# A change to a kernel

A Trainium2 kernel in raw Bass. Each change is traced through the code before it is run; then its result is given, and at the end why.

## The inputs

From the reference program:

~~~python
kernel_name = 'mk_cond_resid_d1_seqx_r4_b29770'
_drawn_inputs = setup_inputs
def setup_inputs(seed: int=0):
    np.random.seed(seed)
    _w = jnp.asarray
    def _rec_inputs():
        import jax
        import jax.numpy as jnp
        _rk = jax.random.key(seed)
        x = -0.000125 + 0.9999 * jax.random.normal(jax.random.fold_in(_rk, 1), (8, 256, 256), jnp.float32)
        _lenS = 256 - jax.random.randint(jax.random.fold_in(_rk, 7), (8,), 0, max(1, 256 // 4) + 1, jnp.int32)
        _lenS2 = 256 - jax.random.randint(jax.random.fold_in(_rk, 8), (8,), 0, max(1, 256 // 4) + 1, jnp.int32)
        cond_1024 = -0.00493535 + 1.00056 * jax.random.normal(jax.random.fold_in(_rk, 11), (8, 256), jnp.float32)
        return (x, cond_1024)
    x, cond_1024 = _rec_inputs()
    def _L0_cond_setup():
        import jax, jax.numpy as jnp
        import numpy as np
        def _lstm(x, h0, Wx, Wh, b):
            H = h0.shape[1]
            xW = jnp.einsum('ntd,dk->ntk', x, Wx) + b
            c0 = jnp.zeros_like(h0)
            def step(carry, xw_t):
                prev_h, prev_c = carry
                a = xw_t + prev_h @ Wh
                i = jax.nn.sigmoid(a[:, :H])
                f = jax.nn.sigmoid(a[:, H:2 * H])
                o = jax.nn.sigmoid(a[:, 2 * H:3 * H])
                g = jnp.tanh(a[:, 3 * H:])
                next_c = f * prev_c + i * g
                next_h = o * jnp.tanh(next_c)
                return ((next_h, next_c), next_h)
            _, hs = jax.lax.scan(step, (h0, c0), jnp.swapaxes(xW, 0, 1))
            return jnp.swapaxes(hs, 0, 1)
        key = jax.random.key(seed)
        k_x, k_h0, k_wx, k_wh = jax.random.split(key, 4)
        N, T, D, H = (64, 128, 256, 256)
        x = jax.random.normal(k_x, (N, T, D), dtype=jnp.float32)
        h0 = jax.random.normal(k_h0, (N, H), dtype=jnp.float32)
        Wx = jax.random.normal(k_wx, (D, 4 * H), dtype=jnp.float32) / jnp.sqrt(jnp.float32(D))
        Wh = jax.random.normal(k_wh, (H, 4 * H), dtype=jnp.float32) / jnp.sqrt(jnp.float32(H))
        b = jnp.zeros((4 * H,), dtype=jnp.float32)
        return {'x': x, 'h0': h0, 'Wx': Wx, 'Wh': Wh, 'b': b}
    _L0_cond_all = _L0_cond_setup()
    _L0_cond_in = {k: v for k, v in _L0_cond_all.items() if k in ('Wx', 'Wh', 'b')}
    del _L0_cond_all
    return {'x': x, 'cond_1024': cond_1024, 'L0_cond_Wx': _L0_cond_in['Wx'], 'L0_cond_Wh': _L0_cond_in['Wh'], 'L0_cond_b': _L0_cond_in['b']}
def setup_inputs(seed=0):
    import zlib
    import numpy as np
    out = dict(_drawn_inputs(seed))
    spreads = {'L0_cond_b': (0.0, 0.1)}
    factors = {'cond_1024': 4.727}
    for name, (base, spread) in spreads.items():
        noise = np.random.default_rng([zlib.crc32(name.encode()), seed]).standard_normal(out[name].shape)
        drawn = base * np.exp(spread * noise) if base else spread * noise
        out[name] = jnp.asarray(drawn.astype(out[name].dtype))
    for name, factor in factors.items():
        out[name] = (out[name] * factor).astype(out[name].dtype)
    return out
~~~

## The kernel

This version passes the check below.

~~~python
from contextlib import ExitStack
import concourse.bass as bass
from concourse import mybir
F32 = mybir.dt.float32
ALU = mybir.AluOpType
ACT = mybir.ActivationFunctionType
def lstm_residual_kernel(nc, x, cond, Wx, Wh, b, out):
    N, T, D = x.shape
    HID = cond.shape[1]
    P = 128
    U = 32
    NJ = P // U
    NC = HID // P
    NM = 4 * NC
    I, F, O, G = range(4)
    BLOCK = P // N
    NBLK = T // BLOCK
    BODY = 4
    NBODY = T // BODY
    QUAD = BODY * N
    PER = BLOCK // BODY
    W = QUAD
    LEAD = 2
    FIRST = BLOCK + LEAD
    BANKS = 6
    STEP = 2 * BANKS * N
    assert D == HID and NC == 2 and T % BLOCK == 0
    PLACE = {(F, 0): 0, (I, 0): 2, (G, 0): 3, (F, 1): 4, (I, 1): 6, (G, 1): 7, (O, 0): 8, (O, 1): 10}
    GAIN = {I: 1.0, F: 1.0, O: 1.0, G: 2.0}
    H_AT = NC * P
    H0_AT = NC * FIRST * N
    B_AT = H0_AT + NC * N
    x_steps = x.rearrange("n t d -> t n d")
    out_steps = out.rearrange("n t d -> t n d")
    with ExitStack() as ctx:
        def sb(name, shape, dt=F32):
            return ctx.enter_context(nc.sbuf_tensor(name, shape, dt))
        def pb(name):
            return ctx.enter_context(nc.psum_tensor(name, [P, 512], F32))
        def sem(name):
            return ctx.enter_context(nc.semaphore(name))
        wx = sb("wx", [P, NC, 4 * HID])
        wh = sb("wh", [P, NC, 4 * HID])
        wx_piece = [sb(f"wx_piece{s}", [P, P]) for s in range(BODY)]
        b_in = sb("b_in", [NM, P])
        bias = sb("bias", [P, NM])
        ident = sb("ident", [P, P])
        cond_in = sb("cond_in", [N, HID])
        x_first = sb("x_first", [P, D])
        x_lead = sb("x_lead", [LEAD * N, D])
        x_rows = sb("x_rows", [P, D])
        xT_first = sb("xT_first", [P, NC, FIRST * N])
        x_quad = sb("x_quad", [QUAD, D])
        xT = sb("xT", [P, NC, P])
        xT_next = sb("xT_next", [P, NC, P])
        signal = sb("signal", [1, T])
        xproj_first = sb("xproj_first", [P, FIRST, STEP])
        xproj = [sb(f"xproj{i}", [P, BLOCK, STEP]) for i in range(2)]
        y = sb("y", [QUAD, NBODY, D])
        h = sb("h", [P, NC, BODY, N])
        f_gate = sb("f_gate", [P, NC, N])
        o_gate = sb("o_gate", [P, NC, N])
        scan = sb("scan", [P, NC, 2, 3 * N])
        states = sb("states", [P, NC, 3 * N])
        tanh_c = sb("tanh_c", [P, NC, N])
        gates_ps = ctx.enter_context(nc.psum_tensor("gates_ps", [P, BANKS, 512], F32))
        proj_ps = pb("proj_ps")
        turn_ps = pb("turn_ps")
        def preact(t, bank, count):
            at = N * ((t - 1) % BODY)
            return gates_ps[:, bank, 0:2 * W].rearrange("p (g w) -> p g w", w=W)[:, 0:count, at:at + N]
        def scan_by(c):
            return scan[:, c, 0, :].rearrange("p (n e) -> p e n", e=3)
        def scan_add(c):
            return scan[:, c, 1, :].rearrange("p (n e) -> p e n", e=3)
        def i_and_g(c):
            flat = scan[:, c, :, :].rearrange("p k e -> p (k e)")
            return flat[:, 2:2 + 2 * (3 * N - 2)].rearrange("p (g e) -> p g e", g=2)[:, :, 0:3 * N - 2:3]
        def c_of(c):
            return states[:, c, :].rearrange("p (n e) -> p e n", e=3)[:, 2, :]
        def projected(t):
            if t < FIRST:
                return xproj_first[:, t, :]
            return xproj[(t - LEAD) // BLOCK % 2][:, (t - LEAD) % BLOCK, :]
        first_ps = [proj_ps, *(gates_ps[:, i, :] for i in range(BANKS)), turn_ps]
        FIRST_ORDER = (NM - 1, *range(NM - 1))
        BY_DVE, BY_ACT = FIRST_ORDER[0:NC * 2], FIRST_ORDER[NC * 2:NM]
        wx_loaded = [sem(f"wx_loaded{c}") for c in range(NC)]
        wh_loaded = sem("wh_loaded")
        b_loaded = sem("b_loaded")
        cond_loaded = sem("cond_loaded")
        x_first_loaded = sem("x_first_loaded")
        x_rows_loaded = sem("x_rows_loaded")
        x_quad_loaded = sem("x_quad_loaded")
        y_loaded = [sem(f"y_loaded{i}") for i in range(4)]
        piece_loaded = [sem(f"piece_loaded{s}") for s in range(BODY)]
        y_stored = sem("y_stored")
        ident_set = sem("ident_set")
        zeros_set = sem("zeros_set")
        bias_set = sem("bias_set")
        pads_set = sem("pads_set")
        wh_scaled = sem("wh_scaled")
        x_turned = sem("x_turned")
        xT_first_set = sem("xT_first_set")
        x_copied = sem("x_copied")
        piece_go = sem("piece_go")
        piece_done = sem("piece_done")
        xproj_ready = sem("xproj_ready")
        seeded = sem("seeded")
        f_done = [sem(f"f_done{c}") for c in range(NC)]
        ig_done = [sem(f"ig_done{c}") for c in range(NC)]
        o_done = [sem(f"o_done{c}") for c in range(NC)]
        f_ready = [sem(f"f_ready{c}") for c in range(NC)]
        scan_ready = [sem(f"scan_ready{c}") for c in range(NC)]
        c_ready = [sem(f"c_ready{c}") for c in range(NC)]
        factors_ready = [sem(f"factors_ready{c}") for c in range(NC)]
        h_ready = [sem(f"h_ready{c}") for c in range(NC)]
        h_turned = sem("h_turned")
        y_ready = sem("y_ready")
        block = ctx.enter_context(nc.Block())
        @block.sync
        def _(sp):
            def load_quad(g):
                t0 = FIRST + BLOCK + BODY * g
                t0, t1 = (t0, min(t0 + BODY, T)) if t0 < T else (T - BODY, T)
                sp.dma_start(x_quad[0:(t1 - t0) * N, :], x_steps[t0:t1]).then_inc(x_quad_loaded, 16)
            def load_y(w):
                sp.dma_start(y[:, w, :], x_steps[BODY * w:BODY * (w + 1)]).then_inc(y_loaded[w % 4], 16)
            def store_y(w):
                sp.wait_ge(y_ready, w + 1)
                sp.dma_start(out_steps[BODY * w:BODY * (w + 1)], y[:, w, :]).then_inc(y_stored, 16)
            def load_piece(i):
                m, c = divmod(i % (NM * NC), NC)
                sp.dma_start(wx_piece[i % BODY][:, :], Wx[P * c:P * (c + 1), P * m:P * (m + 1)]
                             ).then_inc(piece_loaded[i % BODY], 16)
            sp.dma_start(x_first[:, :], x_steps[0:BLOCK]).then_inc(x_first_loaded, 16)
            sp.dma_start(x_lead[:, :], x_steps[BLOCK:FIRST]).then_inc(x_first_loaded, 16)
            sp.dma_start(wx[:, 0, :], Wx[0:P, :]).then_inc(wx_loaded[0], 16)
            sp.dma_start(x_rows[:, :], x_steps[FIRST:FIRST + BLOCK]).then_inc(x_rows_loaded, 16)
            sp.dma_start(wh[:, 0, :], Wh[0:P, :]).then_inc(wh_loaded, 16)
            for i in range(BODY):
                load_piece(i)
            load_quad(0)
            load_y(0)
            load_y(1)
            for w in range(NBODY):
                for s in range(BODY):
                    t = BODY * w + s
                    if t + BODY < T:
                        sp.wait_ge(piece_done, NM + t + 1)
                        load_piece(t + BODY)
                    if s == 0 and w + 2 < NBODY:
                        load_y(w + 2)
                    if s == 2 and w > 0:
                        store_y(w - 1)
                    if s == 2 and w + 1 < NBODY:
                        sp.wait_ge(x_turned, w + 3)
                        load_quad(w + 1)
            store_y(NBODY - 1)
            sp.wait_ge(y_stored, 16 * NBODY)
        @block.gpsimd
        def _(pool):
            nc.gpsimd.memset(ident[:, :], 0.0).then_inc(ident_set, 1)
            pool.wait_ge(ident_set, 1)
            nc.gpsimd.affine_select(out=ident[:, :], in_=ident[:, :], compare_op=ALU.not_equal, fill=1.0,
                                    base=0, pattern=[[-1, P]], channel_multiplier=1).then_inc(ident_set, 1)
            for tile in (xproj_first, *xproj):
                nc.gpsimd.memset(tile[:, :, :], 0.0).then_inc(pads_set, 1)
            for w in range(NBODY):
                for s in range(BODY):
                    t = BODY * w + s
                    if s == 2:
                        pool.wait_ge(x_quad_loaded, 16 * (w + 1))
                        if w > 0:
                            pool.wait_ge(y_ready, w)
                    if t % NC == 0:
                        pool.wait_ge(xproj_ready, BLOCK + t)
                    pool.wait_ge(piece_loaded[s], 16 * (w + 1))
                    if t % BLOCK == 0:
                        pool.wait_ge(x_copied, t + 1)
                    if t % BLOCK == 0 and t > 0:
                        pool.wait_ge(piece_done, NM + t)
                        nc.gpsimd.tensor_copy(xT[:, :, :], xT_next[:, :, :]).then_inc(piece_go, 1)
                    else:
                        nc.gpsimd.memset(signal[:, t:t + 1], 0.0).then_inc(piece_go, 1)
        @block.scalar
        def _(act):
            act.dma_start(b_in[:, :], b.rearrange("(m p) -> m p", p=P)).then_inc(b_loaded, 16)
            act.dma_start(cond_in[:, :], cond[:, :]).then_inc(cond_loaded, 16)
            act.dma_start(wx[:, 1, :], Wx[P:2 * P, :]).then_inc(wx_loaded[1], 16)
            act.dma_start(wh[:, 1, :], Wh[P:2 * P, :]).then_inc(wh_loaded, 16)
            def seed(t, banks):
                if t == 0:
                    act.wait_ge(xproj_ready, BLOCK)
                elif t >= FIRST and (t - LEAD) % BLOCK == 0:
                    act.wait_ge(xproj_ready, BLOCK * ((t - LEAD) // BLOCK + 1))
                at = N * ((t - 1) % BODY)
                places = projected(t).rearrange("p (r g n) -> p r g n", g=2, n=N)
                return nc.scalar.copy(gates_ps[:, banks, 0:2 * W].rearrange("p r (g w) -> p r g w", w=W)[:, :, :, at:at + N],
                                      places[:, banks, :, :])
            def copy_quad(w):
                act.wait_ge(x_turned, w + 3)
                nc.scalar.copy(xT_next[:, :, QUAD * (w % PER):QUAD * (w % PER + 1)],
                               turn_ps[:, 0:NC * QUAD].rearrange("p (c r) -> p c r", c=NC)).then_inc(x_copied, BODY)
            early, late = slice(0, 3), slice(3, BANKS)
            def forget(t, c):
                act.wait_ge(f_done[c], t + 1)
                nc.scalar.activation(f_gate[:, c:c + 1, :], preact(t, 2 * c, 1), ACT.Sigmoid).then_inc(f_ready[c], 1)
            def enter(t, c):
                act.wait_ge(ig_done[c], t + 1)
                nc.scalar.activation(i_and_g(c), preact(t, 2 * c + 1, 2), ACT.Sigmoid).then_inc(scan_ready[c], 1)
            def output(t, c):
                act.wait_ge(o_done[c], t + 1)
                return nc.scalar.activation(o_gate[:, c:c + 1, :], preact(t, 4 + c, 1), ACT.Sigmoid)
            def cell(t, c):
                act.wait_ge(c_ready[c], t + 1)
                return nc.scalar.activation(tanh_c[:, c, :], c_of(c), ACT.Tanh)
            act.wait_ge(zeros_set, 1)
            nc.scalar.activation(o_gate[:, :, :], states[:, :, 0:N], ACT.Sigmoid)
            act.wait_ge(bias_set, 2)
            act.wait_ge(pads_set, 3)
            for m in BY_ACT:
                q, c = divmod(m, NC)
                at = N * PLACE[q, c]
                act.wait_ge(piece_done, FIRST_ORDER.index(m) + 1)
                nc.scalar.activation(xproj_first[:, :, at:at + N],
                                     first_ps[m][:, 0:FIRST * N].rearrange("p (t n) -> p t n", n=N), ACT.Identity,
                                     bias=bias[:, m:m + 1], scale=GAIN[q]).then_inc(xproj_ready, NC)
            seed(0, early)
            seed(0, late).then_inc(seeded, 1)
            for t in range(T):
                if t % BODY == BODY - 1:
                    copy_quad(t // BODY)
                forget(t, 0)
                enter(t, 0)
                forget(t, 1)
                if t + 1 < T:
                    seed(t + 1, early)
                enter(t, 1)
                cell(t, 0)
                output(t, 0).then_inc(factors_ready[0], 1)
                output(t, 1)
                cell(t, 1).then_inc(factors_ready[1], 1)
                if t + 1 < T:
                    seed(t + 1, late).then_inc(seeded, 1)
        @block.vector
        def _(dve):
            def copy_proj(count, m, to, steps, ps, start):
                q, c = divmod(m, NC)
                at = N * PLACE[q, c]
                dve.wait_ge(piece_done, count)
                return nc.vector.tensor_scalar(to[:, 0:steps, at:at + N],
                                               ps[:, start * N:(start + steps) * N].rearrange("p (t n) -> p t n", n=N),
                                               GAIN[q], bias[:, m:m + 1], ALU.mult, ALU.add)
            def add_x(w):
                dve.wait_ge(y_loaded[w % 4], 16 * (w // 4 + 1))
                dve.wait_ge(h_turned, NC * (w + 2))
                nc.vector.tensor_tensor(y[:, w, :], turn_ps[0:QUAD, H_AT:H_AT + D], y[:, w, :], ALU.add).then_inc(y_ready, 1)
            def step(t):
                def keep(c):
                    dve.wait_ge(f_ready[c], t + 1)
                    nc.vector.tensor_tensor(scan_add(c)[:, 2, :], f_gate[:, c, :], c_of(c), ALU.mult).then_inc(scan_ready[c], 1)
                def new_c(c):
                    dve.wait_ge(scan_ready[c], 2 * (t + 1))
                    nc.vector.tensor_tensor_scan(states[:, c, :], scan[:, c, 0, :], scan[:, c, 1, :], 0.0, ALU.mult, ALU.add
                                                 ).then_inc(c_ready[c], 1)
                def hidden(c):
                    dve.wait_ge(factors_ready[c], t + 1)
                    if t % BODY == 0:
                        dve.wait_ge(h_turned, NC * (t // BODY) + c + 1)
                    nc.vector.tensor_tensor(h[:, c, t % BODY, :], o_gate[:, c, :], tanh_c[:, c, :], ALU.mult
                                            ).then_inc(h_ready[c], 1)
                keep(0)
                new_c(0)
                keep(1)
                new_c(1)
                hidden(0)
                hidden(1)
            nc.vector.memset(states[:, :, :], 0.0).then_inc(zeros_set, 1)
            for c in range(NC):
                nc.vector.memset(scan_by(c)[:, 0, :], 0.0).then_inc(zeros_set, 1)
                nc.vector.memset(scan_by(c)[:, 1, :], 2.0).then_inc(zeros_set, 1)
                nc.vector.memset(scan_add(c)[:, 1, :], -1.0).then_inc(zeros_set, 1)
            nc.vector.memset(h[:, :, 0:BODY - 1, :], 0.0).then_inc(zeros_set, 1)
            dve.wait_ge(x_turned, 1)
            nc.vector.tensor_copy(xT_first[:, :, :].rearrange("p c r -> p (c r)"), turn_ps[:, 0:H0_AT]
                                  ).then_inc(xT_first_set, 1)
            nc.vector.tensor_scalar(bias[:, 0:NC * G], turn_ps[:, B_AT:B_AT + NC * G], GAIN[I], None, ALU.mult
                                    ).then_inc(bias_set, 1)
            nc.vector.tensor_scalar(bias[:, NC * G:NM], turn_ps[:, B_AT + NC * G:B_AT + NM], GAIN[G], None, ALU.mult
                                    ).then_inc(bias_set, 1)
            for c in range(NC):
                nc.vector.tensor_scalar(h[:, c, BODY - 1, :], turn_ps[:, H0_AT + N * c:H0_AT + N * (c + 1)], 1.0, None,
                                        ALU.mult).then_inc(h_ready[c], 1)
            dve.wait_ge(x_turned, 2)
            nc.vector.tensor_copy(xT[:, :, :].rearrange("p c r -> p (c r)"), turn_ps[:, H_AT:H_AT + NC * P]
                                  ).then_inc(x_copied, 1)
            dve.wait_ge(bias_set, 2)
            dve.wait_ge(zeros_set, 8)
            dve.wait_ge(pads_set, 3)
            for m in BY_DVE:
                copy_proj(FIRST_ORDER.index(m) + 1, m, xproj_first, FIRST, first_ps[m], 0).then_inc(xproj_ready, NC)
            dve.wait_ge(wh_loaded, 16 * NC)
            nc.vector.tensor_scalar(wh[:, :, G * HID:4 * HID], wh[:, :, G * HID:4 * HID], 2.0, None, ALU.mult
                                    ).then_inc(wh_scaled, 1)
            for k in range(NBLK):
                for s in range(BLOCK):
                    step(BLOCK * k + s)
                    if s % NC == NC - 1:
                        m = s // NC
                        copy_proj(NM + BLOCK * k + s + 1, m, xproj[(k + 1) % 2], BLOCK, proj_ps, 0).then_inc(xproj_ready, NC)
                    if s % BODY == 0 and (k or s):
                        add_x(PER * k + s // BODY - 1)
            add_x(NBODY - 1)
        @block.tensor
        def _(pe):
            def turn_x():
                for c in range(NC):
                    last = nc.tensor.transpose(turn_ps[:, H_AT + P * c:H_AT + P * (c + 1)], x_rows[:, P * c:P * (c + 1)], ident[:, :])
                last.then_inc(x_turned, 1)
            def turn_quad():
                for c in range(NC):
                    last = nc.tensor.transpose(turn_ps[:, QUAD * c:QUAD * (c + 1)], x_quad[:, P * c:P * (c + 1)],
                                               ident[0:QUAD, 0:QUAD])
                last.then_inc(x_turned, 1)
            def turn_h():
                for c in range(NC):
                    nc.tensor.transpose(turn_ps[0:QUAD, H_AT + P * c:H_AT + P * (c + 1)],
                                        h[:, c, :, :].rearrange("p t n -> p (t n)"), ident[:, :]).then_inc(h_turned, 1)
            def recur(c, q, to, z0=0, z1=BODY, cols=U):
                bank, at = PLACE[q, to] // 2, W * (PLACE[q, to] % 2) + N * z0
                for j in range(P // cols):
                    col = HID * q + P * to + cols * j
                    last = nc.tensor.matmul(gates_ps[cols * j:cols * (j + 1), bank, at:at + N * (z1 - z0)],
                                            wh[:, c, col:col + cols], h[:, c, z0:z1, :].rearrange("p t n -> p (t n)"),
                                            start=False, stop=(c == NC - 1), skip_group_check=True)
                return last
            def step(t, s):
                z = (s - 1) % BODY
                one = (z, z + 1)
                pe.wait_ge(h_ready[0], t + (s + 1))
                for q in (F, I, G):
                    recur(0, q, 0)
                recur(0, F, 1)
                pe.wait_ge(h_ready[1], t + (s + 1))
                recur(1, F, 0, *one).then_inc(f_done[0], 1)
                recur(1, I, 0, *one)
                recur(1, G, 0, *one).then_inc(ig_done[0], 1)
                recur(1, F, 1).then_inc(f_done[1], 1)
                pe.wait_ge(seeded, t + (s + 1))
                for q in (I, G):
                    recur(0, q, 1)
                recur(1, I, 1, *one)
                recur(1, G, 1, *one).then_inc(ig_done[1], 1)
                for c in range(NC):
                    last = recur(c, O, 0)
                last.then_inc(o_done[0], 1)
                recur(0, O, 1, *((1, BODY) if s == 0 else (0, s)))
                recur(1, O, 1).then_inc(o_done[1], 1)
                if s == 0:
                    turn_h()
                c = s % NC
                pe.wait_ge(piece_go, t + (s + 1))
                last = nc.tensor.matmul(proj_ps[:, 0:P], wx_piece[s][:, :], xT[:, c, :], start=(c == 0), stop=(c == NC - 1),
                                        skip_group_check=True)
                last.then_inc(piece_done, 1)
                if s == 2:
                    turn_quad()
            def warm_up(count):
                for _ in range(count):
                    nc.tensor.matmul(gates_ps[:, BANKS - 1, 0:P], ident[:, :], ident[:, :], start=True, stop=True)
            pe.wait_ge(ident_set, 2)
            warm_up(6)
            pe.wait_ge(x_first_loaded, 32)
            for c in range(NC):
                at = FIRST * N * c
                nc.tensor.transpose(turn_ps[:, at:at + P], x_first[:, P * c:P * (c + 1)], ident[:, :])
                nc.tensor.transpose(turn_ps[:, at + P:at + FIRST * N], x_lead[:, P * c:P * (c + 1)],
                                    ident[0:LEAD * N, 0:LEAD * N])
            pe.wait_ge(cond_loaded, 16)
            for c in range(NC):
                nc.tensor.transpose(turn_ps[:, H0_AT + N * c:H0_AT + N * (c + 1)], cond_in[:, P * c:P * (c + 1)],
                                    ident[0:N, 0:N])
            pe.wait_ge(b_loaded, 16)
            nc.tensor.transpose(turn_ps[:, B_AT:B_AT + NM], b_in[:, :], ident[0:NM, 0:NM]).then_inc(x_turned, 1)
            warm_up(3)
            pe.wait_ge(xT_first_set, 1)
            pe.wait_ge(bias_set, 2)
            for c in range(NC):
                pe.wait_ge(h_ready[c], 1)
            for c in range(NC):
                pe.wait_ge(wx_loaded[c], 16)
                for m in FIRST_ORDER:
                    last = nc.tensor.matmul(first_ps[m][:, 0:FIRST * N], wx[:, c, P * m:P * (m + 1)], xT_first[:, c, :],
                                            start=(c == 0), stop=(c == NC - 1), skip_group_check=True)
                    if c == NC - 1:
                        last.then_inc(piece_done, 1)
                    if c == NC - 1 and m == NM - 1:
                        pe.wait_ge(x_rows_loaded, 16)
                        turn_x()
            pe.wait_ge(xproj_ready, BLOCK)
            pe.wait_ge(wh_scaled, 1)
            pe.wait_ge(seeded, 1)
            pe.wait_ge(x_copied, 1)
            with pe.Fori(0, T, BODY) as t:
                for s in range(BODY):
                    step(t, s)
            for c in range(NC):
                pe.wait_ge(h_ready[c], T + 1)
            pe.wait_ge(x_copied, T + 1)
            turn_h()
_INS = ['x', 'cond_1024', 'L0_cond_Wx', 'L0_cond_Wh', 'L0_cond_b']
_OUTS = [((8, 256, 256), 'float32')]
def kernel(**inputs):
    import numpy as _np
    import concourse.bacc as _bacc
    from concourse import mybir as _mybir
    from concourse.bass_utils import run_bass_kernel_spmd as _run
    nc = _bacc.Bacc("TRN2", target_bir_lowering=False, num_devices=1)
    arrays, args = {}, []
    for name in _INS:
        a = _np.ascontiguousarray(inputs[name])
        arrays[f"in_{name}_dram"] = a
        args.append(nc.dram_tensor(f"in_{name}_dram", a.shape, _mybir.dt.from_np(a.dtype), kind="ExternalInput").ap())
    for i, (shape, dtype) in enumerate(_OUTS):
        dt = _mybir.dt.from_np(_np.dtype(dtype))
        args.append(nc.dram_tensor(f"out_{i}_dram", shape, dt, kind="ExternalOutput").ap())
    lstm_residual_kernel(nc, *args)
    r = _run(nc, [arrays], core_ids=[0])
    got = tuple(r.results[0][f"out_{i}_dram"] for i in range(len(_OUTS)))
    return got[0]
~~~

## The check

Each version is built for the chip and then run in the instruction-level simulator with its race detector on. The run must end, and the outputs must be finite and agree with the reference within bounds. A version can fail by a data race, a semaphore race, a deadlock, NaN or inf, wrong values, a read of memory that it has not written, or a refusal by the build. The simulator fills memory that was never written with NaN and refuses most reads of bytes that still belong to an earlier tile.

## Change 1, to the kernel above

~~~diff
--- before.py
+++ after.py
@@ -9,19 +9,18 @@
     HID = cond.shape[1]
     P = 128
     U = 32
-    NJ = P // U
+    NA = P // U
     NC = HID // P
     NM = 4 * NC
     I, F, O, G = range(4)
     BLOCK = P // N
     NBLK = T // BLOCK
     BODY = 4
-    NBODY = T // BODY
-    QUAD = BODY * N
-    PER = BLOCK // BODY
-    W = QUAD
-    LEAD = 2
+    W = BODY * N
+    LEAD = 4
     FIRST = BLOCK + LEAD
+    EACH = U // BLOCK
+    NQ = N // EACH
     BANKS = 6
     STEP = 2 * BANKS * N
     assert D == HID and NC == 2 and T % BLOCK == 0
@@ -31,7 +30,8 @@
     H0_AT = NC * FIRST * N
     B_AT = H0_AT + NC * N
     x_steps = x.rearrange("n t d -> t n d")
-    out_steps = out.rearrange("n t d -> t n d")
+    x_squares = x.rearrange("(q e) t (c a j) -> c a e t q j", e=EACH, c=NC, j=U)
+    out_squares = out.rearrange("(q e) t (c a j) -> c a e t q j", e=EACH, c=NC, j=U)
     with ExitStack() as ctx:
         def sb(name, shape, dt=F32):
             return ctx.enter_context(nc.sbuf_tensor(name, shape, dt))
@@ -50,13 +50,13 @@
         x_lead = sb("x_lead", [LEAD * N, D])
         x_rows = sb("x_rows", [P, D])
         xT_first = sb("xT_first", [P, NC, FIRST * N])
-        x_quad = sb("x_quad", [QUAD, D])
-        xT = sb("xT", [P, NC, P])
-        xT_next = sb("xT_next", [P, NC, P])
-        signal = sb("signal", [1, T])
+        rows = sb("rows", [P, NBLK + 1, NQ, NC, U])
+        xT = sb("xT", [P, NQ, NC, U])
+        hist = sb("hist", [P, NQ, NC, EACH, BLOCK])
+        h_rows = sb("h_rows", [P, NQ, NC, U])
+        signal = sb("signal", [1, NBLK])
         xproj_first = sb("xproj_first", [P, FIRST, STEP])
-        xproj = [sb(f"xproj{i}", [P, BLOCK, STEP]) for i in range(2)]
-        y = sb("y", [QUAD, NBODY, D])
+        xproj = [sb(f"xproj{i}", [P, BLOCK, STEP]) for i in range(3)]
         h = sb("h", [P, NC, BODY, N])
         f_gate = sb("f_gate", [P, NC, N])
         o_gate = sb("o_gate", [P, NC, N])
@@ -81,20 +81,20 @@
         def projected(t):
             if t < FIRST:
                 return xproj_first[:, t, :]
-            return xproj[(t - LEAD) // BLOCK % 2][:, (t - LEAD) % BLOCK, :]
+            return xproj[(t - LEAD) // BLOCK % 3][:, (t - LEAD) % BLOCK, :]
         first_ps = [proj_ps, *(gates_ps[:, i, :] for i in range(BANKS)), turn_ps]
         FIRST_ORDER = (NM - 1, *range(NM - 1))
         BY_DVE, BY_ACT = FIRST_ORDER[0:NC * 2], FIRST_ORDER[NC * 2:NM]
+        PARTS = NC * NA * EACH
         wx_loaded = [sem(f"wx_loaded{c}") for c in range(NC)]
         wh_loaded = sem("wh_loaded")
         b_loaded = sem("b_loaded")
         cond_loaded = sem("cond_loaded")
         x_first_loaded = sem("x_first_loaded")
         x_rows_loaded = sem("x_rows_loaded")
-        x_quad_loaded = sem("x_quad_loaded")
-        y_loaded = [sem(f"y_loaded{i}") for i in range(4)]
-        piece_loaded = [sem(f"piece_loaded{s}") for s in range(BODY)]
-        y_stored = sem("y_stored")
+        rows_loaded = [sem(f"rows_loaded{i}") for i in range(4)]
+        rows_stored = sem("rows_stored")
+        edges_set = sem("edges_set")
         ident_set = sem("ident_set")
         zeros_set = sem("zeros_set")
         bias_set = sem("bias_set")
@@ -102,7 +102,7 @@
         wh_scaled = sem("wh_scaled")
         x_turned = sem("x_turned")
         xT_first_set = sem("xT_first_set")
-        x_copied = sem("x_copied")
+        xT_set = sem("xT_set")
         piece_go = sem("piece_go")
         piece_done = sem("piece_done")
         xproj_ready = sem("xproj_ready")
@@ -115,79 +115,74 @@
         c_ready = [sem(f"c_ready{c}") for c in range(NC)]
         factors_ready = [sem(f"factors_ready{c}") for c in range(NC)]
         h_ready = [sem(f"h_ready{c}") for c in range(NC)]
+        hist_ready = sem("hist_ready")
         h_turned = sem("h_turned")
-        y_ready = sem("y_ready")
+        rows_ready = sem("rows_ready")
         block = ctx.enter_context(nc.Block())
         @block.sync
         def _(sp):
-            def load_quad(g):
-                t0 = FIRST + BLOCK + BODY * g
-                t0, t1 = (t0, min(t0 + BODY, T)) if t0 < T else (T - BODY, T)
-                sp.dma_start(x_quad[0:(t1 - t0) * N, :], x_steps[t0:t1]).then_inc(x_quad_loaded, 16)
-            def load_y(w):
-                sp.dma_start(y[:, w, :], x_steps[BODY * w:BODY * (w + 1)]).then_inc(y_loaded[w % 4], 16)
-            def store_y(w):
-                sp.wait_ge(y_ready, w + 1)
-                sp.dma_start(out_steps[BODY * w:BODY * (w + 1)], y[:, w, :]).then_inc(y_stored, 16)
-            def load_piece(i):
-                m, c = divmod(i % (NM * NC), NC)
-                sp.dma_start(wx_piece[i % BODY][:, :], Wx[P * c:P * (c + 1), P * m:P * (m + 1)]
-                             ).then_inc(piece_loaded[i % BODY], 16)
+            def part(blk, i):
+                c, i = divmod(i, NA * EACH)
+                a, e = divmod(i, EACH)
+                t0 = LEAD + BLOCK * (blk - 1)
+                lo, hi = max(t0, 0), min(t0 + BLOCK, T)
+                p0 = U * a + BLOCK * e
+                return (c, a, e, slice(lo, hi)), rows[p0 + lo - t0:p0 + hi - t0, blk, :, c, :]
+            def load_rows(blk, i):
+                where, tile = part(blk, i)
+                sp.dma_start(tile, x_squares[where]).then_inc(rows_loaded[blk % 4], 16)
+            def store_rows(blk, i):
+                where, tile = part(blk, i)
+                sp.dma_start(out_squares[where], tile).then_inc(rows_stored, 16)
             sp.dma_start(x_first[:, :], x_steps[0:BLOCK]).then_inc(x_first_loaded, 16)
-            sp.dma_start(x_lead[:, :], x_steps[BLOCK:FIRST]).then_inc(x_first_loaded, 16)
-            sp.dma_start(wx[:, 0, :], Wx[0:P, :]).then_inc(wx_loaded[0], 16)
-            sp.dma_start(x_rows[:, :], x_steps[FIRST:FIRST + BLOCK]).then_inc(x_rows_loaded, 16)
+            sp.dma_start(b_in[:, :], b.rearrange("(m p) -> m p", p=P)).then_inc(b_loaded, 16)
+            sp.dma_start(cond_in[:, :], cond[:, :]).then_inc(cond_loaded, 16)
             sp.dma_start(wh[:, 0, :], Wh[0:P, :]).then_inc(wh_loaded, 16)
-            for i in range(BODY):
-                load_piece(i)
-            load_quad(0)
-            load_y(0)
-            load_y(1)
-            for w in range(NBODY):
-                for s in range(BODY):
-                    t = BODY * w + s
-                    if t + BODY < T:
-                        sp.wait_ge(piece_done, NM + t + 1)
-                        load_piece(t + BODY)
-                    if s == 0 and w + 2 < NBODY:
-                        load_y(w + 2)
-                    if s == 2 and w > 0:
-                        store_y(w - 1)
-                    if s == 2 and w + 1 < NBODY:
-                        sp.wait_ge(x_turned, w + 3)
-                        load_quad(w + 1)
-            store_y(NBODY - 1)
-            sp.wait_ge(y_stored, 16 * NBODY)
+            sp.dma_start(x_rows[:, :], x[:, FIRST:FIRST + BLOCK, :]).then_inc(x_rows_loaded, 16)
+            sp.wait_ge(edges_set, 2)
+            for i in range(PARTS):
+                load_rows(0, i)
+            for k in range(NBLK):
+                for s in range(BLOCK):
+                    sp.wait_ge(piece_done, NM + BLOCK * k + s + 1)
+                    for blk in (1, 2, 3) if k == 0 else (k + 3,):
+                        if blk <= NBLK:
+                            load_rows(blk, s)
+                    if s >= BLOCK // 2:
+                        sp.wait_ge(rows_ready, k + 1)
+                        for i in range(2):
+                            store_rows(k, 2 * s - BLOCK + i)
+            sp.wait_ge(rows_ready, NBLK + 1)
+            for i in range(PARTS):
+                store_rows(NBLK, i)
+            sp.wait_ge(rows_stored, 16 * PARTS * (NBLK + 1))
         @block.gpsimd
         def _(pool):
             nc.gpsimd.memset(ident[:, :], 0.0).then_inc(ident_set, 1)
             pool.wait_ge(ident_set, 1)
             nc.gpsimd.affine_select(out=ident[:, :], in_=ident[:, :], compare_op=ALU.not_equal, fill=1.0,
                                     base=0, pattern=[[-1, P]], channel_multiplier=1).then_inc(ident_set, 1)
+            for blk in (0, NBLK):
+                nc.gpsimd.memset(rows[:, blk, :, :, :], 0.0).then_inc(edges_set, 1)
             for tile in (xproj_first, *xproj):
                 nc.gpsimd.memset(tile[:, :, :], 0.0).then_inc(pads_set, 1)
-            for w in range(NBODY):
-                for s in range(BODY):
-                    t = BODY * w + s
-                    if s == 2:
-                        pool.wait_ge(x_quad_loaded, 16 * (w + 1))
-                        if w > 0:
-                            pool.wait_ge(y_ready, w)
-                    if t % NC == 0:
-                        pool.wait_ge(xproj_ready, BLOCK + t)
-                    pool.wait_ge(piece_loaded[s], 16 * (w + 1))
-                    if t % BLOCK == 0:
-                        pool.wait_ge(x_copied, t + 1)
-                    if t % BLOCK == 0 and t > 0:
-                        pool.wait_ge(piece_done, NM + t)
-                        nc.gpsimd.tensor_copy(xT[:, :, :], xT_next[:, :, :]).then_inc(piece_go, 1)
-                    else:
-                        nc.gpsimd.memset(signal[:, t:t + 1], 0.0).then_inc(piece_go, 1)
+            for c in range(NC):
+                pool.wait_ge(wx_loaded[c], 16)
+            for t in range(T):
+                if t % NC == 0:
+                    pool.wait_ge(xproj_ready, BLOCK + t)
+                m, c = divmod(t % (NM * NC), NC)
+                copied = nc.gpsimd.tensor_copy(wx_piece[t % BODY][:, :], wx[:, c, P * m:P * (m + 1)])
+                if t % BLOCK == 0:
+                    pool.wait_ge(xT_set, min(t // BLOCK + 1, NBLK - 1))
+                    nc.gpsimd.memset(signal[:, t // BLOCK:t // BLOCK + 1], 0.0).then_inc(piece_go, 1)
+                else:
+                    copied.then_inc(piece_go, 1)
         @block.scalar
         def _(act):
-            act.dma_start(b_in[:, :], b.rearrange("(m p) -> m p", p=P)).then_inc(b_loaded, 16)
-            act.dma_start(cond_in[:, :], cond[:, :]).then_inc(cond_loaded, 16)
-            act.dma_start(wx[:, 1, :], Wx[P:2 * P, :]).then_inc(wx_loaded[1], 16)
+            act.dma_start(x_lead[:, :], x_steps[BLOCK:FIRST]).then_inc(x_first_loaded, 16)
+            for c in range(NC):
+                act.dma_start(wx[:, c, :], Wx[P * c:P * (c + 1), :]).then_inc(wx_loaded[c], 16)
             act.dma_start(wh[:, 1, :], Wh[P:2 * P, :]).then_inc(wh_loaded, 16)
             def seed(t, banks):
                 if t == 0:
@@ -198,10 +193,16 @@
                 places = projected(t).rearrange("p (r g n) -> p r g n", g=2, n=N)
                 return nc.scalar.copy(gates_ps[:, banks, 0:2 * W].rearrange("p r (g w) -> p r g w", w=W)[:, :, :, at:at + N],
                                       places[:, banks, :, :])
-            def copy_quad(w):
-                act.wait_ge(x_turned, w + 3)
-                nc.scalar.copy(xT_next[:, :, QUAD * (w % PER):QUAD * (w % PER + 1)],
-                               turn_ps[:, 0:NC * QUAD].rearrange("p (c r) -> p c r", c=NC)).then_inc(x_copied, BODY)
+            def keep_h(group):
+                for c in range(NC):
+                    act.wait_ge(h_ready[c], BODY * (group + 1) + 1)
+                at = (BODY * group - LEAD) % BLOCK
+                if at == 0:
+                    act.wait_ge(h_turned, (BODY * group - LEAD) // BLOCK + 1)
+                for c in range(NC):
+                    last = nc.scalar.copy(hist[:, :, c, :, at:at + BODY],
+                                          h[:, c, :, :].rearrange("p t (q e) -> p q e t", q=NQ))
+                last.then_inc(hist_ready, 1)
             early, late = slice(0, 3), slice(3, BANKS)
             def forget(t, c):
                 act.wait_ge(f_done[c], t + 1)
@@ -229,8 +230,8 @@
             seed(0, early)
             seed(0, late).then_inc(seeded, 1)
             for t in range(T):
-                if t % BODY == BODY - 1:
-                    copy_quad(t // BODY)
+                if t and t % BODY == 0:
+                    keep_h(t // BODY - 1)
                 forget(t, 0)
                 enter(t, 0)
                 forget(t, 1)
@@ -243,19 +244,33 @@
                 cell(t, 1).then_inc(factors_ready[1], 1)
                 if t + 1 < T:
                     seed(t + 1, late).then_inc(seeded, 1)
+            keep_h(T // BODY - 1)
         @block.vector
         def _(dve):
-            def copy_proj(count, m, to, steps, ps, start):
+            def copy_proj(count, m, tile, ps):
                 q, c = divmod(m, NC)
                 at = N * PLACE[q, c]
+                to = tile[:, :, at:at + N]
+                if tile is xproj_first:
+                    ps = ps.rearrange("p (t n) -> p t n", n=N)
+                else:
+                    to, ps = to.rearrange("p t n -> p n t"), ps.rearrange("p (n t) -> p n t", n=N)
                 dve.wait_ge(piece_done, count)
-                return nc.vector.tensor_scalar(to[:, 0:steps, at:at + N],
-                                               ps[:, start * N:(start + steps) * N].rearrange("p (t n) -> p t n", n=N),
-                                               GAIN[q], bias[:, m:m + 1], ALU.mult, ALU.add)
-            def add_x(w):
-                dve.wait_ge(y_loaded[w % 4], 16 * (w // 4 + 1))
-                dve.wait_ge(h_turned, NC * (w + 2))
-                nc.vector.tensor_tensor(y[:, w, :], turn_ps[0:QUAD, H_AT:H_AT + D], y[:, w, :], ALU.add).then_inc(y_ready, 1)
+                return nc.vector.tensor_scalar(to, ps, GAIN[q], bias[:, m:m + 1], ALU.mult, ALU.add)
+            def squares(tile):
+                return tile.rearrange("p q c i -> p (q c i)")
+            def turn_x(blk):
+                dve.wait_ge(rows_loaded[blk % 4], 16 * PARTS * (blk // 4 + 1))
+                nc.vector.transpose(squares(xT[:, :, :, :]), squares(rows[:, blk, :, :, :])).then_inc(xT_set, 1)
+            def turn_h(blk):
+                dve.wait_ge(hist_ready, BLOCK // BODY * blk + 1 if blk < NBLK else T // BODY)
+                nc.vector.transpose(squares(h_rows[:, :, :, :]), hist[:, :, :, :, :].rearrange("p q c e t -> p (q c e t)")
+                                    ).then_inc(h_turned, 1)
+            def add_h(blk):
+                dve.wait_ge(rows_loaded[blk % 4], 16 * PARTS * (blk // 4 + 1))
+                dve.wait_ge(h_turned, blk + 1)
+                nc.vector.tensor_tensor(squares(rows[:, blk, :, :, :]), squares(h_rows[:, :, :, :]),
+                                        squares(rows[:, blk, :, :, :]), ALU.add).then_inc(rows_ready, 1)
             def step(t):
                 def keep(c):
                     dve.wait_ge(f_ready[c], t + 1)
@@ -266,8 +281,8 @@
                                                  ).then_inc(c_ready[c], 1)
                 def hidden(c):
                     dve.wait_ge(factors_ready[c], t + 1)
-                    if t % BODY == 0:
-                        dve.wait_ge(h_turned, NC * (t // BODY) + c + 1)
+                    if t % BODY == 0 and t > 0:
+                        dve.wait_ge(hist_ready, t // BODY)
                     nc.vector.tensor_tensor(h[:, c, t % BODY, :], o_gate[:, c, :], tanh_c[:, c, :], ALU.mult
                                             ).then_inc(h_ready[c], 1)
                 keep(0)
@@ -281,6 +296,7 @@
                 nc.vector.memset(scan_by(c)[:, 0, :], 0.0).then_inc(zeros_set, 1)
                 nc.vector.memset(scan_by(c)[:, 1, :], 2.0).then_inc(zeros_set, 1)
                 nc.vector.memset(scan_add(c)[:, 1, :], -1.0).then_inc(zeros_set, 1)
+            nc.vector.memset(hist[:, :, :, :, :], 0.0).then_inc(zeros_set, 1)
             nc.vector.memset(h[:, :, 0:BODY - 1, :], 0.0).then_inc(zeros_set, 1)
             dve.wait_ge(x_turned, 1)
             nc.vector.tensor_copy(xT_first[:, :, :].rearrange("p c r -> p (c r)"), turn_ps[:, 0:H0_AT]
@@ -293,13 +309,14 @@
                 nc.vector.tensor_scalar(h[:, c, BODY - 1, :], turn_ps[:, H0_AT + N * c:H0_AT + N * (c + 1)], 1.0, None,
                                         ALU.mult).then_inc(h_ready[c], 1)
             dve.wait_ge(x_turned, 2)
-            nc.vector.tensor_copy(xT[:, :, :].rearrange("p c r -> p (c r)"), turn_ps[:, H_AT:H_AT + NC * P]
-                                  ).then_inc(x_copied, 1)
+            nc.vector.tensor_copy(xT[:, :, :, :].rearrange("p q c i -> p c q i"),
+                                  turn_ps[:, H_AT:H_AT + NC * P].rearrange("p (c q i) -> p c q i", c=NC, q=NQ)
+                                  ).then_inc(xT_set, 1)
             dve.wait_ge(bias_set, 2)
-            dve.wait_ge(zeros_set, 8)
+            dve.wait_ge(zeros_set, 9)
             dve.wait_ge(pads_set, 3)
             for m in BY_DVE:
-                copy_proj(FIRST_ORDER.index(m) + 1, m, xproj_first, FIRST, first_ps[m], 0).then_inc(xproj_ready, NC)
+                copy_proj(FIRST_ORDER.index(m) + 1, m, xproj_first, first_ps[m][:, 0:FIRST * N]).then_inc(xproj_ready, NC)
             dve.wait_ge(wh_loaded, 16 * NC)
             nc.vector.tensor_scalar(wh[:, :, G * HID:4 * HID], wh[:, :, G * HID:4 * HID], 2.0, None, ALU.mult
                                     ).then_inc(wh_scaled, 1)
@@ -308,31 +325,27 @@
                     step(BLOCK * k + s)
                     if s % NC == NC - 1:
                         m = s // NC
-                        copy_proj(NM + BLOCK * k + s + 1, m, xproj[(k + 1) % 2], BLOCK, proj_ps, 0).then_inc(xproj_ready, NC)
-                    if s % BODY == 0 and (k or s):
-                        add_x(PER * k + s // BODY - 1)
-            add_x(NBODY - 1)
+                        copy_proj(NM + BLOCK * k + s + 1, m, xproj[(k + 1) % 3], proj_ps[:, 0:P]).then_inc(xproj_ready, NC)
+                    if s == BLOCK - 1 and k + 3 <= NBLK:
+                        turn_x(k + 3)
+                    if s == 4:
+                        turn_h(k)
+                    if s == 6:
+                        add_h(k)
+            turn_h(NBLK)
+            add_h(NBLK)
         @block.tensor
         def _(pe):
             def turn_x():
                 for c in range(NC):
                     last = nc.tensor.transpose(turn_ps[:, H_AT + P * c:H_AT + P * (c + 1)], x_rows[:, P * c:P * (c + 1)], ident[:, :])
                 last.then_inc(x_turned, 1)
-            def turn_quad():
-                for c in range(NC):
-                    last = nc.tensor.transpose(turn_ps[:, QUAD * c:QUAD * (c + 1)], x_quad[:, P * c:P * (c + 1)],
-                                               ident[0:QUAD, 0:QUAD])
-                last.then_inc(x_turned, 1)
-            def turn_h():
-                for c in range(NC):
-                    nc.tensor.transpose(turn_ps[0:QUAD, H_AT + P * c:H_AT + P * (c + 1)],
-                                        h[:, c, :, :].rearrange("p t n -> p (t n)"), ident[:, :]).then_inc(h_turned, 1)
-            def recur(c, q, to, z0=0, z1=BODY, cols=U):
+            def recur(c, q, to, z0=0, z1=BODY):
                 bank, at = PLACE[q, to] // 2, W * (PLACE[q, to] % 2) + N * z0
-                for j in range(P // cols):
-                    col = HID * q + P * to + cols * j
-                    last = nc.tensor.matmul(gates_ps[cols * j:cols * (j + 1), bank, at:at + N * (z1 - z0)],
-                                            wh[:, c, col:col + cols], h[:, c, z0:z1, :].rearrange("p t n -> p (t n)"),
+                for a in range(NA):
+                    col = HID * q + P * to + U * a
+                    last = nc.tensor.matmul(gates_ps[U * a:U * (a + 1), bank, at:at + N * (z1 - z0)],
+                                            wh[:, c, col:col + U], h[:, c, z0:z1, :].rearrange("p t n -> p (t n)"),
                                             start=False, stop=(c == NC - 1), skip_group_check=True)
                 return last
             def step(t, s):
@@ -357,15 +370,11 @@
                 last.then_inc(o_done[0], 1)
                 recur(0, O, 1, *((1, BODY) if s == 0 else (0, s)))
                 recur(1, O, 1).then_inc(o_done[1], 1)
-                if s == 0:
-                    turn_h()
                 c = s % NC
                 pe.wait_ge(piece_go, t + (s + 1))
-                last = nc.tensor.matmul(proj_ps[:, 0:P], wx_piece[s][:, :], xT[:, c, :], start=(c == 0), stop=(c == NC - 1),
+                last = nc.tensor.matmul(proj_ps[:, 0:P], wx_piece[s][:, :], xT[:, :, c, :], start=(c == 0), stop=(c == NC - 1),
                                         skip_group_check=True)
                 last.then_inc(piece_done, 1)
-                if s == 2:
-                    turn_quad()
             def warm_up(count):
                 for _ in range(count):
                     nc.tensor.matmul(gates_ps[:, BANKS - 1, 0:P], ident[:, :], ident[:, :], start=True, stop=True)
@@ -401,14 +410,9 @@
             pe.wait_ge(xproj_ready, BLOCK)
             pe.wait_ge(wh_scaled, 1)
             pe.wait_ge(seeded, 1)
-            pe.wait_ge(x_copied, 1)
             with pe.Fori(0, T, BODY) as t:
                 for s in range(BODY):
                     step(t, s)
-            for c in range(NC):
-                pe.wait_ge(h_ready[c], T + 1)
-            pe.wait_ge(x_copied, T + 1)
-            turn_h()
 _INS = ['x', 'cond_1024', 'L0_cond_Wx', 'L0_cond_Wh', 'L0_cond_b']
 _OUTS = [((8, 256, 256), 'float32')]
 def kernel(**inputs):
~~~

### Trace

1. The hunks, in order.
   - Constants: NA replaces NJ. QUAD, PER and NBODY go. W=32, LEAD=4, FIRST=20, EACH=2, NQ=4. The 6-D views `x_squares` and `out_squares` are new.
   - Buffers: `rows`, `hist` and `h_rows` are added. `xT` becomes [P,4,2,32]. `xproj` grows to three tiles. `x_quad`, `xT_next` and `y` go.
   - Semaphores: `rows_loaded[4]`, `rows_stored`, `edges_set`, `xT_set`, `hist_ready` and `rows_ready` are added. PARTS=16.
   - Sync queue: loads and stores square parts.
   - Pool: zeroes edges and copies `wx` pieces.
   - Scalar: `keep_h`.
   - Vector: `turn_x`, `turn_h` and `add_h` by 32x32 transposes; `copy_proj` in n-major order; `zeros_set` 9.
   - Tensor: `turn_quad` and `turn_h` go; the moving operand is `xT[:, :, c, :]`.

2. Prologue layout in `turn_ps`. The x transposes use columns 0-159 and 160-319. H0_AT=2·20·8=320 and B_AT=336, ending at 344 of 512. `x_lead` is [32,256] with `ident[0:32,0:32]`. `x_first_loaded` 32 takes 16 from each of two queues, and only the full sum is waited for. The first projections use 160 columns. The later `turn_x` on PE writes 256-511, clear of m=7's 0-159, and follows `xT_first_set`, `bias_set` and `h_ready`. Sound.

3. Is the column order of `xT` consistent? `x[:, FIRST:FIRST + BLOCK, :]` gives row n·16+t. The copy puts column r=32q+i at `xT[:, q, c, i]`, where n=2q+e and i=16e+t. The product therefore has columns (n t), and `ps.rearrange("p (n t) -> p n t", n=N)` reads that order against `to` as n,t. For later blocks, row 32a+16e+t, column (q,c,j) holds x[2q+e, t, 128c+32a+j]. Transposing 32x32 blocks puts it at partition 32a+j, column (q,c,16e+t). The two agree, and the Trainium skill's VectorE page describes that transpose as independent 32x32 blocks, which is what is wanted.

4. Which block is in `xT`? Block b starts at t0=4+16(b-1). `x_rows` is steps 20-35, block 2, used at k=0 and written to `xproj[1]`; `projected(20)` reads (20-4)//16%3=1. Block 3 is turned at k=0, s=15 and used at k=1. Block 16 is turned at k=13 and used at k=14. `xT_set` reaches 1+14=15, and Pool asks min(k+1, 15). k=15 reuses block 16 for values never read. Overwriting `xT` follows `copy_proj` at s=15, which waits piece_done NM+16k+16, so the readers have finished.

5. Is an `xproj` slot overwritten early? At k it takes steps 16k+20 to 16k+35; its former contents are steps 16k-28 to 16k-13, already seeded. With two tiles the old contents would run to 16k+3, so the third is needed and present. Seeding t=20 waits for 32=16+8·2, all of k=0.

6. Four tiles now increment `pads_set`, yet both waits stay at 3. Does `xproj[2]` escape? The order is xproj_first, then 0, 1, 2, so the third spare's memset is not covered directly. Vector first writes `xproj[2]` at k=1, s=1, after piece_done 26. That needs `piece_go` 18, from Pool instructions far behind the memset on the same queue. The skill gives the GpSimd queue as strict FIFO per core, and an instruction completes only when all eight cores signal. The later Pool completion thus orders the memset, and Scalar's reads follow through `xproj_ready`.

7. Weight pieces. At t, m and c come from divmod(t%16, 2), matching `m = s // NC`. `wx_piece[t % 4]` was last read at t-4. For even t, `xproj_ready` 16+t means `copy_proj` at t-1 ran, hence matmul t-1 is done; odd t inherits the wait for t-1, covering t-2. The same wait protects `proj_ps` from a start=True matmul while Vector reads it.

8. At t%16==0 the copy has no increment; a one-element memset on `signal` releases PE. Can that release precede the other cores' copy shares? No later Pool instruction reads the copied bytes, so the cross-core stale read does not apply. Idle cores must still answer for the memset, in their own FIFO order, and writes count as done only when drained. The release follows the copy. A detector that gave Pool no completion order would object; that is a residual risk.

9. `rows` loads. Block 0 has t0=-12, so lo=0, hi=4, partitions p0+12 to p0+15. Block 16 has 244-256, 12 rows. Both blocks are zeroed first and the sync queue waits `edges_set` 2, so the whole-tile reads are written bytes. Source and tile are both [rows,4,32]. The tile takes 17·256·4=17408 bytes per partition while the 65536-byte `y` goes, so space falls.

10. Can increments of two blocks mix on one `rows_loaded`? Blocks 0 and 4 share semaphore 0. The wait is 16·16=256, then 512. Block 4 loads after piece_done 25, and `piece_go` 17 needs `xT_set` 2, set after `add_h(0)` passed its wait. Blocks 1 and 5: block 5 loads at k=2, after `turn_x(4)`, which follows `add_h(1)`. Block 16 reaches 1280 at k=13, after `add_h(12)`. No wait has two ways to be met.

11. `hist`. Group 0 writes at=12; groups 1-4 write 0, 4, 8, 12. `turn_h(k)` waits 4k+1: 1 at k=0, 33 at k=8, and 64 for the tail. Group 4k+1 has at=0 and waits `h_turned` k+1, so the transpose has read. In the tail, groups 61-63 fill 0-11; 12-15 keep old finite values that are never stored. The memset makes `zeros_set` 1+6+1+1=9, as waited. The copy is [P,4,2,4] on each side, with (q e) equal to n.

12. Does any wait form a cycle? `keep_h(g)` at the head of Scalar's step 4(g+1) needs `h_ready` 4(g+1)+1, from Vector's previous step. Vector's `turn_h(0)` comes after step 4, and Scalar's need for `h_turned` 1 is at step 8. `hidden` at t%4==0 waits `hist_ready` t/4, already posted at the head of Scalar's step. `turn_x(k+3)` waits for loads gated on piece_done of t=16k+15, which PE reaches without it; the stores wait on `add_h(k)` from s=6. No cycle, and `h` is not overwritten before it is kept.

13. `h_rows` is read by `add_h` only after `h_turned` blk+1. `rows` is added in place after `turn_x` read it on the same engine blocks earlier, then stored after `rows_ready` k+1; s=8..15 store parts 0-15. Total 16·16·17=4352 matches the last wait. Both `add_h` inputs start at partition 0, so the VectorE quadrant warning does not arise.

14. Operand legality. Moving `xT[:, :, c, :]` is [128,4,32], 128 columns, against a 2-D output of 128; an element-step pattern along each partition is expressible, though a shape check by the builder is unseen. The fp32 transpose's dtype support is likewise not said by the Trainium skill. Pool touches only SBUF.

15. The removed `turn_h` and `x_copied` waits leave no reader behind: `turn_ps` is unused after the prologue, and `piece_go` 1 covers the first `xT`. The riskiest access is the Pool copy released by the `signal` memset, together with `xproj[2]`'s uncounted pad; both close on Pool's order through `memset(signal[...]).then_inc(piece_go, 1)`. No fault remains on paper, so a pass is forecast, the main doubt being treatment of Pool's completion order.

Verdict before the run: it passes the check (chance of passing: 77 in 100).

### Result

The version passed the check. It also gave the right result on a Trainium2 chip.

## Why change 1 passed

A near version failed with a semaphore race:

~~~text
SemaphoreRace: DVE (I-6476) waits for semaphore $107 rows_loaded0 >= 256, which can be met by SP (I-58) (incremented it to 16), SP (I-59) (incremented it to 32), SP (I-60) (incremented it to 48), SP (I-61) (incremented it to 64), SP (I-62) (incremented it to 80), SP (I-63) (incremented it to 96), SP (I-64) (incremented it to 112), SP (I-65) (incremented it to 128), SP (I-66) (incremented it to 144), SP (I-67) (incremented it to 160), SP (I-68) (incremented it to 176), SP (I-69) (incremented it to 192), SP (I-70) (incremented it to 208), SP (I-71) (incremented it to 224), SP (I-72) (incremented it to 240), SP (I-73) (incremented it to 256) and also by SP (I-64) (incremented it to 112), SP (I- [cut]
~~~

From that version to this one:

~~~diff
--- before.py
+++ after.py
@@ -93,5 +93,5 @@
         x_first_loaded = sem("x_first_loaded")
         x_rows_loaded = sem("x_rows_loaded")
-        rows_loaded = [sem(f"rows_loaded{i}") for i in range(3)]
+        rows_loaded = [sem(f"rows_loaded{i}") for i in range(4)]
         rows_stored = sem("rows_stored")
         edges_set = sem("edges_set")
@@ -131,5 +131,5 @@
             def load_rows(blk, i):
                 where, tile = part(blk, i)
-                sp.dma_start(tile, x_squares[where]).then_inc(rows_loaded[blk % 3], 16)
+                sp.dma_start(tile, x_squares[where]).then_inc(rows_loaded[blk % 4], 16)
             def store_rows(blk, i):
                 where, tile = part(blk, i)
@@ -261,5 +261,5 @@
                 return tile.rearrange("p q c i -> p (q c i)")
             def turn_x(blk):
-                dve.wait_ge(rows_loaded[blk % 3], 16 * PARTS * (blk // 3 + 1))
+                dve.wait_ge(rows_loaded[blk % 4], 16 * PARTS * (blk // 4 + 1))
                 nc.vector.transpose(squares(xT[:, :, :, :]), squares(rows[:, blk, :, :, :])).then_inc(xT_set, 1)
             def turn_h(blk):
@@ -268,5 +268,5 @@
                                     ).then_inc(h_turned, 1)
             def add_h(blk):
-                dve.wait_ge(rows_loaded[blk % 3], 16 * PARTS * (blk // 3 + 1))
+                dve.wait_ge(rows_loaded[blk % 4], 16 * PARTS * (blk // 4 + 1))
                 dve.wait_ge(h_turned, blk + 1)
                 nc.vector.tensor_tensor(squares(rows[:, blk, :, :, :]), squares(h_rows[:, :, :, :]),
~~~

The change was easiest to break at the load counts. In trip k=0 `for blk in (1, 2, 3) if k == 0 else (k + 3,):` issues blocks 1, 2 and 3, and no wait for block 0 to be consumed comes before s=8, where the store branch's `sp.wait_ge(rows_ready, k + 1)` stands, so loads of four blocks can be in flight.

The near version used `rows_loaded[blk % 3]`: blocks 0 and 3 shared `rows_loaded0`, and a wait for 256 could be met by increments of both. The message names I-58 to I-73, sixteen loads, PARTS=16, which are block 0. The waiter is `add_h(0)`: no other wait asks 256 of semaphore 0, since `turn_x(3)` asks 512. The alternative list is cut, but it begins at I-64, so increments of a later block must make up the count, and block 3 is the only one on that semaphore issued that early.

The deciding rule stands in the message and in the Trainium skill's DMA page, which asks for one semaphore per in-flight slot.

`rows_loaded[blk % 4]` gives those four blocks separate counts. Block 4, next on semaphore 0, waits `piece_done` 25; that needs `piece_go` 17, which Pool releases only after `xT_set` 2. `turn_x(3)` sets that at k=0, s=15, behind `add_h(0)` at s=6 on the Vector queue. The same chain holds for later blocks: block 16 loads at k=13, after `add_h(12)`.

The trace in hindsight. The forecast was right. Step 10 decided it: it asked whether two blocks can mix on one `rows_loaded` and closed it with the `piece_go` 17 and `xT_set` 2 chain.

Step 8 left open whether the checker orders the Pool copy before the `signal` memset's release, and step 14 left the builder's shape check and the fp32 transpose open. The simulator pass settles these for the checker, and the right result on the chip agrees for that run. Step 15 ranked the Pool release as riskiest, while the near run failed at the counts step 10 had closed.

To carry over. When one change issues several blocks of loads at once over rotating semaphores, count the blocks that can be in flight before the first wait is passed. Then find the wait that orders the next load on each semaphore behind the last wait on its previous block, or behind the increments which that wait counted.
